# Early activation-table loads on the scalar engine through a small scratch tensor, and a separated store wait on the Pool engine

A Trainium2 kernel in raw Bass, reviewed for correctness before it was run.

## The reference

~~~python
import numpy as np
import jax
import jax.numpy as jnp
def _softmax(x, axis=-1):
    return jax.nn.softmax(x, axis=axis)
def _gelu(x):
    return jax.nn.gelu(x, approximate=True)
def _silu(x):
    return jax.nn.silu(x)
def _sigmoid(x):
    return jax.nn.sigmoid(x)
def _layernorm(x, axis=-1, eps=1e-05):
    m = jnp.mean(x, axis=axis, keepdims=True)
    v = jnp.var(x, axis=axis, keepdims=True)
    return (x - m) / jnp.sqrt(v + eps)
def _scatter_add(tgt, idx, src, axis=0):
    return tgt.at[idx].add(src)
def _segment_sum(src, seg, n):
    return jax.ops.segment_sum(src, seg, n)
kernel_name = 'mk_recurrent_d1_jaxref_r4_1a1044'
def setup_inputs(seed: int=0):
    np.random.seed(seed)
    _w = jnp.asarray
    def _L0_attn_setup():
        import jax, jax.numpy as jnp
        import numpy as np
        BASE_THETA = 0.5
        K_DOP = 0.2
        K_NOR = 0.15
        K_SERO = 0.1
        DIM = 256
        key = jax.random.key(seed)
        ks = jax.random.split(key, 9)
        scale = 1.0 / np.sqrt(DIM)
        x = jax.random.normal(ks[0], (2, 512, DIM), dtype=jnp.float32)
        Wq = jax.random.normal(ks[1], (DIM, DIM), dtype=jnp.float32) * scale
        bq = jnp.zeros((DIM,), dtype=jnp.float32)
        Wk = jax.random.normal(ks[2], (DIM, DIM), dtype=jnp.float32) * scale
        bk = jnp.zeros((DIM,), dtype=jnp.float32)
        Wv = jax.random.normal(ks[3], (DIM, DIM), dtype=jnp.float32) * scale
        bv = jnp.zeros((DIM,), dtype=jnp.float32)
        Wo = jax.random.normal(ks[4], (DIM, DIM), dtype=jnp.float32) * scale
        bo = jnp.zeros((DIM,), dtype=jnp.float32)
        return {'x': x, 'Wq': Wq, 'bq': bq, 'Wk': Wk, 'bk': bk, 'Wv': Wv, 'bv': bv, 'Wo': Wo, 'bo': bo}
    _L0_attn_in = _L0_attn_setup()
    def _L0_ffn_setup():
        import jax, jax.numpy as jnp
        import numpy as np
        B, S, D, E, H = (4, 512, 256, 8, 1024)
        key = jax.random.key(seed)
        ks = jax.random.split(key, 7)
        scale_d = 1.0 / np.sqrt(D)
        scale_h = 1.0 / np.sqrt(H)
        return {'x': jax.random.normal(ks[0], (B, S, D), dtype=jnp.float32), 'Wr': jax.random.uniform(ks[1], (D, E), jnp.float32, -scale_d, scale_d), 'br': jnp.zeros((E,), jnp.float32), 'W1': jax.random.uniform(ks[2], (E, D, H), jnp.float32, -scale_d, scale_d), 'b1': jax.random.uniform(ks[3], (E, H), jnp.float32, -scale_d, scale_d), 'W2': jax.random.uniform(ks[4], (E, H, D), jnp.float32, -scale_h, scale_h), 'b2': jax.random.uniform(ks[5], (E, D), jnp.float32, -scale_h, scale_h)}
    _L0_ffn_in = _L0_ffn_setup()
    _d = {'L0_attn_x': _L0_attn_in['x'], 'L0_attn_Wq': _L0_attn_in['Wq'], 'L0_attn_bq': _L0_attn_in['bq'], 'L0_attn_Wk': _L0_attn_in['Wk'], 'L0_attn_bk': _L0_attn_in['bk'], 'L0_attn_Wv': _L0_attn_in['Wv'], 'L0_attn_bv': _L0_attn_in['bv'], 'L0_attn_Wo': _L0_attn_in['Wo'], 'L0_attn_bo': _L0_attn_in['bo'], 'L0_ffn_Wr': _L0_ffn_in['Wr'], 'L0_ffn_br': _L0_ffn_in['br'], 'L0_ffn_W1': _L0_ffn_in['W1'], 'L0_ffn_b1': _L0_ffn_in['b1'], 'L0_ffn_W2': _L0_ffn_in['W2'], 'L0_ffn_b2': _L0_ffn_in['b2']}
    _x0 = _d['L0_attn_x']
    _d['L0_attn_x'] = jax.random.normal(jax.random.fold_in(jax.random.key(seed), 1), (4, 1024, 256), dtype=_x0.dtype)
    del _x0
    return _d
def reference(L0_attn_x, L0_attn_Wq, L0_attn_bq, L0_attn_Wk, L0_attn_bk, L0_attn_Wv, L0_attn_bv, L0_attn_Wo, L0_attn_bo, L0_ffn_Wr, L0_ffn_br, L0_ffn_W1, L0_ffn_b1, L0_ffn_W2, L0_ffn_b2):
    def _L0_attn_ref(x, Wq, bq, Wk, bk, Wv, bv, Wo, bo):
        import jax, jax.numpy as jnp
        import numpy as np
        BASE_THETA = 0.5
        K_DOP = 0.2
        K_NOR = 0.15
        K_SERO = 0.1
        DIM = 256
        q = jnp.einsum('bsd,ed->bse', x, Wq) + bq
        k = jnp.einsum('bsd,ed->bse', x, Wk) + bk
        v = jnp.einsum('bsd,ed->bse', x, Wv) + bv
        qk = jnp.einsum('bsd,btd->bst', q, k)
        theta = BASE_THETA + K_DOP * jax.nn.sigmoid(qk) + K_NOR * jnp.tanh(qk) + K_SERO * jax.nn.relu(qk)
        attn = jax.nn.softmax(theta, axis=-1)
        out = jnp.einsum('bst,btd->bsd', attn, v)
        return jnp.einsum('bsd,ed->bse', out, Wo) + bo
    def _L0_ffn_ref(x, Wr, br, W1, b1, W2, b2):
        import jax, jax.numpy as jnp
        import numpy as np
        B, S, D, E, H = (4, 512, 256, 8, 1024)
        route_logits = jnp.einsum('bsd,de->bse', x, Wr) + br
        routing_weights = jax.nn.softmax(route_logits, axis=-1)
        selected_expert = jnp.argmax(routing_weights, axis=-1)
        num_experts = W1.shape[0]
        out = jnp.zeros_like(x)
        for e in range(num_experts):
            h = jax.nn.gelu(jnp.einsum('bsd,dh->bsh', x, W1[e]) + b1[e], approximate=False)
            y = jnp.einsum('bsh,hd->bsd', h, W2[e]) + b2[e]
            out = jnp.where((selected_expert == e)[..., None], y, out)
        return out
    x = L0_attn_x
    xn = _layernorm(x, axis=-1)
    s = _L0_attn_ref(xn, L0_attn_Wq, L0_attn_bq, L0_attn_Wk, L0_attn_bk, L0_attn_Wv, L0_attn_bv, L0_attn_Wo, L0_attn_bo)
    g = _silu(_L0_ffn_ref(xn, L0_ffn_Wr, L0_ffn_br, L0_ffn_W1, L0_ffn_b1, L0_ffn_W2, L0_ffn_b2))
    x = x + s * g
    return x
_drawn_inputs = setup_inputs
def setup_inputs(seed=0):
    import zlib
    import numpy as np
    out = dict(_drawn_inputs(seed))
    spreads = {'L0_attn_bq': (0.0, 0.8),
     'L0_attn_bk': (0.0, 0.8),
     'L0_attn_bv': (0.0, 0.8),
     'L0_attn_bo': (0.0, 0.8),
     'L0_ffn_br': (0.0, 0.612)}
    factors = {'L0_attn_Wq': 4.104,
     'L0_attn_Wk': 3.927,
     'L0_attn_Wv': 3.808,
     'L0_attn_Wo': 3.193,
     'L0_ffn_Wr': 3.069,
     'L0_ffn_W1': 3.018,
     'L0_ffn_b1': 8.0,
     'L0_ffn_W2': 2.841,
     'L0_ffn_b2': 8.0}
    for name, (base, spread) in spreads.items():
        noise = np.random.default_rng([zlib.crc32(name.encode()), seed]).standard_normal(out[name].shape)
        drawn = base * np.exp(spread * noise) if base else spread * noise
        out[name] = jnp.asarray(drawn.astype(out[name].dtype))
    for name, factor in factors.items():
        out[name] = (out[name] * factor).astype(out[name].dtype)
    return out
~~~

## The kernel before

This version passed the check below.

Parts that the change does not touch are left out, as marked.

~~~python
from contextlib import ExitStack
import concourse.bass as bass
from concourse import mybir
P = 128
F32 = mybir.dt.float32
F32R = mybir.dt.float32r
I32 = mybir.dt.int32
ALU = mybir.AluOpType
ACT = mybir.ActivationFunctionType
X = mybir.AxisListType.X
LN_EPS = 1e-5
BASE_THETA, K_SIGMOID, K_TANH, K_RELU = 0.5, 0.2, 0.15, 0.1
def block_attention_moe(nc, x, Wq, bq, Wk, bk, Wv, bv, Wo, bo, Wr, br, W1, b1, W2, b2, out):
    B, S, D = x.shape
    E, _, H = W1.shape
    DC = D // P
    HC = H // P
    TPB = S // P
    NT = B * TPB
    MAX_TILES = NT + E - 1
    HALF = S // 2
    SM = E + 2
    VW = D + 2
    assert (P, DC, HALF) == (128, 2, 512) and TPB == 8
    x_rows = x.rearrange("b s d -> (b s) d")
    out_rows = out.rearrange("b s d -> (b s) d")
    sorted_x = nc.dram_tensor("sorted_x", ((MAX_TILES + 1) * P, D), F32, kind="Internal").ap()
    sorted_g = nc.dram_tensor("sorted_g", (MAX_TILES * P, D), F32, kind="Internal").ap()
    with ExitStack() as ctx:
        def sb(name, shape, dt=F32):
            return ctx.enter_context(nc.sbuf_tensor(name, shape, dt))
        def sem(name):
            return ctx.enter_context(nc.semaphore(name))
        ps = ctx.enter_context(nc.psum_tensor("ps", [P, 8, 512], F32))
        ident = sb("ident", [P, P])
        before = sb("before", [P, P])
        ones = sb("ones", [P, P])
        zeros = sb("zeros", [P, D])
        bias_rows = sb("bias_rows", [E * HC + 3 * DC, P])
        bias_cols = sb("bias_cols", [P, E * HC + 3 * DC])
        BQ, BK, BV = E * HC, E * HC + DC, E * HC + 2 * DC
        bo_row = sb("bo_row", [1, D])
        br_all = sb("br_all", [P, E])
        b2_all = sb("b2_all", [P, E * D])
        kappa = sb("kappa", [P, 1])
        r_col = sb("r_col", [P, DC])
        attn_const = sb("attn_const", [P, D])
        M_hi, M_lo = sb("M_hi", [P, DC, D], F32R), sb("M_lo", [P, DC, D], F32R)
        G_hi, G_lo = sb("G_hi", [P, DC, D], F32R), sb("G_lo", [P, DC, D], F32R)
        R_hi, R_lo = sb("R_hi", [P, DC, SM], F32R), sb("R_lo", [P, DC, SM], F32R)
        small_w = sb("small_w", [P, DC, SM])
        xn_all = sb("xn_all", [P, NT, D])
        xn_cur = sb("xn_cur", [P, TPB, D])
        xnT_hi, xnT_lo = sb("xnT_hi", [P, DC, S], F32R), sb("xnT_lo", [P, DC, S], F32R)
        stats = sb("stats", [P, TPB, 6])
        mean_var = sb("mean_var", [P, TPB, 2])
        std = sb("std", [P, TPB])
        rstd = sb("rstd", [P, TPB])
        logits = sb("logits", [P, E, NT])
        c_all = sb("c_all", [P, NT])
        slot_i = sb("slot_i", [P, NT], I32)
        first_tile = sb("first_tile", [P, E + 1], I32)
        qkvo_in, small_in, b2_in = sem("qkvo_in"), sem("small_in"), sem("b2_in")
        x_in = [sem(f"x_in{b}") for b in range(B)]
        x_ready = sem("x_ready")
        masks_ready, pool_step = sem("masks_ready"), sem("pool_step")
        dve_step = sem("dve_step")
        const_pe, const_act, const_dve = sem("const_pe"), sem("const_act"), sem("const_dve")
        zeros_ready, fill_done, tail_filled = sem("zeros_ready"), sem("fill_done"), sem("tail_filled")
        passed = sem("passed")
        var_ready, std_ready, ln_step = sem("var_ready"), sem("std_ready"), sem("ln_step")
        xn_ready, xn_kept = sem("xn_ready"), sem("xn_kept")
        lnT_done, lnT_hi, lnT_lo = sem("lnT_done"), sem("lnT_hi"), sem("lnT_lo")
        logits_done, logits_kept = sem("logits_done"), sem("logits_kept")
        onehot_ready, counts_done = sem("onehot_ready"), sem("counts_done")
        slots_ready, scattered = sem("slots_ready"), sem("scattered")
        w1_in, w2_in, w_split = sem("w1_in"), sem("w2_in"), sem("w_split")
        row_in, rowT_done, rowT_hi, rowT_ready = (sem("row_in"), sem("rowT_done"), sem("rowT_hi"),
                                                  sem("rowT_ready"))
        hid_done, gelu_done, hid_hi, hid_ready = (sem("hid_done"), sem("gelu_done"),
                                                  sem("hid_hi"), sem("hid_ready"))
        y_done, y_biased, y_tanh, g_ready, g_stored = (sem("y_done"), sem("y_biased"),
                                                       sem("y_tanh"), sem("g_ready"),
                                                       sem("g_stored"))
        cur_in = sem("cur_in")
        prep_done, prep_hi, prep_ready = sem("prep_done"), sem("prep_hi"), sem("prep_ready")
        c_ready = sem("c_ready")
        scores_done, acts_done = sem("scores_done"), sem("acts_done")
        mixed, theta_done, exp_done = sem("mixed"), sem("theta_done"), sem("exp_done")
        pT_done, pT_hi0, pT_hi1, pT_ready = (sem("pT_done"), sem("pT_hi0"), sem("pT_hi1"),
                                             sem("pT_ready"))
        pv_done, rden_ready, half_s_ready = sem("pv_done"), sem("rden_ready"), sem("half_s_ready")
        slot_ready = sem("slot_ready")
        g_in = [sem("g_in0"), sem("g_in1")]
        xt_in = [sem("xt_in0"), sem("xt_in1")]
        out_sent = [sem("out_sent0"), sem("out_sent1")]
        scaled, out_ready = sem("scaled"), sem("out_ready")
        wq_raw, wv_raw = sb("wq_raw", [P, DC, D]), sb("wv_raw", [P, DC, D])
        wk_raw = sb("wk_raw", [P, DC, D + 1])
        wo_raw, woT = sb("wo_raw", [P, DC, D]), sb("woT", [P, DC, D])
        bq_wide, bv_wide = sb("bq_wide", [P, DC, P]), sb("bv_wide", [P, DC, P])
        expert_id = sb("expert_id", [P, E, NT])
        keep_scan = sb("keep_scan", [P, E, NT])
        best = sb("best", [P, NT])
        tagged = sb("tagged", [P, E, NT])
        onehot = sb("onehot", [P, E, NT])
        totals = sb("totals", [P, E, NT])
        running = sb("running", [P, E, NT])
        slot_f = sb("slot_f", [P, NT])
        tiles_i = sb("tiles_i", [P, 2, E], I32)
        tiles_f = sb("tiles_f", [P, 3, E])
        with ExitStack() as experts:
            def ex(name, shape, dt=F32):
                return experts.enter_context(nc.sbuf_tensor(name, shape, dt))
            w1_raw, w2_raw = ex("w1_raw", [P, DC, H]), ex("w2_raw", [P, HC, D])
            row = ex("row", [P, D])
            w1_hi = [ex(f"w1_hi{i}", [P, DC, H], F32R) for i in range(2)]
            w1_lo = [ex(f"w1_lo{i}", [P, DC, H], F32R) for i in range(2)]
            w2_hi = [ex(f"w2_hi{i}", [P, HC, D], F32R) for i in range(2)]
            w2_lo = [ex(f"w2_lo{i}", [P, HC, D], F32R) for i in range(2)]
            rowT_h, rowT_l = ex("rowT_h", [P, DC, P], F32R), ex("rowT_l", [P, DC, P], F32R)
            hid = ex("hid", [P, HC, P])
            hid_h, hid_l = ex("hid_h", [P, HC, P], F32R), ex("hid_l", [P, HC, P], F32R)
            y_sb, y_t, g_sb = ex("y_sb", [P, D]), ex("y_t", [P, D]), ex("g_sb", [P, D])
        u_hi, u_lo = sb("u_hi", [P, DC, S], F32R), sb("u_lo", [P, DC, S], F32R)
        v_hi, v_lo = sb("v_hi", [P, TPB, VW], F32R), sb("v_lo", [P, TPB, VW], F32R)
        theta = sb("theta", [P, 2, S])
        tanh_s = sb("tanh_s", [P, S])
        relu_s = sb("relu_s", [P, S])
        neg_max = sb("neg_max", [P, 2, 2])
        pT_hi, pT_lo = sb("pT_hi", [P, TPB, P], F32R), sb("pT_lo", [P, TPB, P], F32R)
        c_cur = sb("c_cur", [P, 2, TPB])
        rden = sb("rden", [P, 2])
        half_s = sb("half_s", [P, 2, D])
        g_tile = sb("g_tile", [P, 2, D])
        x_tile = sb("x_tile", [P, 2, D])
        slot_cur = sb("slot_cur", [P, 2], I32)
        block = ctx.enter_context(nc.Block())
        b1_rows = b1.rearrange("e (c p) -> (e c) p", p=P)
        chunked = lambda w: w.rearrange("(c p) n -> p c n", p=P)
        S_BANK, PT_BANK, O_BANK = 0, 4, 6
        GROUPS = [(0, 4), (4, 6), (6, 8)]
        NG = len(GROUPS)
        HID_BANKS = [0, 1, 2, 3, 5, 7]
        HB = len(HID_BANKS)
        def hid_ps(j):
            return ps[:, HID_BANKS[j % HB], (j // HB) * P:(j // HB + 1) * P]
        JT, JU, JV = 4, 4, TPB
        JOBS = JT + JU + JV
        KA = K_SIGMOID / 2
        KT, KR = K_TANH / KA, K_RELU / KA
        def wait_apart(engine, semaphore, value):
            engine.wait_ge(semaphore, value)
            engine.sem_inc(passed, 1)
        @block.sync
        def _(sp):
            for b in range(B):
                sp.dma_start(xn_all[:, b * TPB:(b + 1) * TPB, :],
                             x_rows[b * S:(b + 1) * S, :].rearrange("(i p) d -> p i d", p=P)
                             ).then_inc(x_in[b], 16)
            sp.wait_ge(zeros_ready, 1)
            sp.dma_start(sorted_x.rearrange("(i p) d -> p i d", p=P),
                         zeros[:, :].rearrange("p (a d) -> p a d", a=1)
                         .to_broadcast([P, MAX_TILES + 1, D])).then_inc(fill_done, 16)
            sp.dma_start(sorted_g[NT * P:, :].rearrange("(i p) d -> p i d", p=P),
                         zeros[:, :].rearrange("p (a d) -> p a d", a=1)
                         .to_broadcast([P, MAX_TILES - NT, D])).then_inc(tail_filled, 16)
            sp.wait_ge(tail_filled, 16)
            sp.sem_inc(g_stored, 16)
            for b in range(B):
                sp.wait_ge(x_in[b], 16)
                sp.sem_inc(x_ready, 1)
            sp.wait_ge(scattered, 16 * NT)
            sp.wait_ge(slots_ready, 1)
            sp.dma_start(row[:, :], sorted_x[0:P, :]).then_inc(row_in, 16)
            with sp.Fori(0, E) as e:
                t0 = sp.value_load(first_tile[0:1, bass.ds(e, 1)], min_val=0, max_val=MAX_TILES - 1)
                t1 = sp.value_load(first_tile[0:1, bass.ds(e + 1, 1)], min_val=1, max_val=MAX_TILES)
                with sp.Fori(t0, t1) as t:
                    sp.wait_ge(rowT_done, t + 1)
                    sp.dma_start(row[:, :], sorted_x[bass.ds(t * P + P, P), :]).then_inc(row_in, 16)
                    sp.wait_ge(g_ready, t + 1)
                    sp.dma_start(sorted_g[bass.ds(t * P, P), :], g_sb[:, :]).then_inc(g_stored, 16)
            sp.wait_ge(xn_kept, B + 1)
            sp.dma_start(xn_cur[:, :, :], xn_all[:, 0:TPB, :]).then_inc(cur_in, 16)
            for j in range(2):
                sp.dma_start(x_tile[:, j, :], x_rows[j * P:(j + 1) * P, :]).then_inc(xt_in[j], 16)
            def batch(b, last):
                if not last:
                    sp.wait_ge(prep_done, b * JOBS + JT)
                    sp.dma_start(xn_cur[:, :, :], xn_all[:, bass.ds(b * TPB + TPB, TPB), :]
                                 ).then_inc(cur_in, 16)
                for j in range(TPB):
                    sp.wait_ge(out_ready, b * TPB + j + 1)
                    sp.dma_start(out_rows[bass.ds(b * S + j * P, P), :], g_tile[:, j % 2, :]
                                 ).then_inc(out_sent[j % 2], 16)
                    if not (last and j + 2 >= TPB):
                        sp.dma_start(x_tile[:, j % 2, :], x_rows[bass.ds(b * S + (j + 2) * P, P), :]
                                     ).then_inc(xt_in[j % 2], 16)
            with sp.Fori(0, B - 1) as b:
                batch(b, False)
            batch(B - 1, True)
            for j in range(2):
                sp.wait_ge(out_sent[j], 16 * NT // 2)
        @block.gpsimd
        def _(pool):
            nc.gpsimd.memset(zeros[:, :], 0.0).then_inc(zeros_ready, 1)
            nc.gpsimd.memset(ident[:, :], 0.0).then_inc(pool_step, 1)
            nc.gpsimd.memset(before[:, :], 1.0).then_inc(pool_step, 1)
            pool.wait_ge(pool_step, 2)
            nc.gpsimd.affine_select(out=ident[:, :], in_=ident[:, :], compare_op=ALU.not_equal, fill=1.0,
                                    base=0, pattern=[[-1, P]], channel_multiplier=1).then_inc(masks_ready, 1)
            nc.gpsimd.affine_select(out=before[:, :], in_=before[:, :], compare_op=ALU.is_gt, fill=0.0,
                                    base=0, pattern=[[1, P]], channel_multiplier=-1).then_inc(masks_ready, 1)
            nc.gpsimd.iota(expert_id[:, :, :], pattern=[[1, E], [0, NT]], base=0, channel_multiplier=0,
                           allow_small_or_imprecise_dtypes=True).then_inc(masks_ready, 1)
            pool.sem_inc(xn_kept, 1)
            with pool.Fori(0, B) as b:
                wait_apart(pool, xn_ready, b + 1)
                nc.gpsimd.tensor_copy(xn_all[:, bass.ds(b * TPB, TPB), :], xn_cur[:, :, :]).then_inc(xn_kept, 1)
            pool.wait_ge(fill_done, 16)
            pool.wait_ge(slots_ready, 1)
            pool.wait_ge(xn_kept, B + 1)
            for i in range(NT):
                pool.indirect_dma_start(sorted_x, bass.IndirectOffsetOnAxis(ap=slot_i[:, i:i + 1], axis=0),
                                        xn_all[:, i, :], None).then_inc(scattered, 16)
            def load_weights(e):
                pool.dma_start(w1_raw[:, :, :], W1[bass.ds(e, 1)].rearrange(
                    "a (c p) n -> p (a c) n", p=P)).then_inc(w1_in, 16)
                pool.dma_start(w2_raw[:, :, :], W2[bass.ds(e, 1)].rearrange(
                    "a (c p) n -> p (a c) n", p=P)).then_inc(w2_in, 16)
            def split_weights(e, par):
                wait_apart(pool, w1_in, e * 16 + 16)
                nc.gpsimd.tensor_copy(w1_hi[par][:, :, :], w1_raw[:, :, :]).then_inc(w_split, 1)
                pool.wait_ge(w_split, e * 4 + 1)
                nc.gpsimd.tensor_tensor(w1_lo[par][:, :, :], w1_raw[:, :, :],
                                        w1_hi[par][:, :, :].bitcast(F32), ALU.subtract).then_inc(w_split, 1)
                wait_apart(pool, w2_in, e * 16 + 16)
                nc.gpsimd.tensor_copy(w2_hi[par][:, :, :], w2_raw[:, :, :]).then_inc(w_split, 1)
                pool.wait_ge(w_split, e * 4 + 3)
                nc.gpsimd.tensor_tensor(w2_lo[par][:, :, :], w2_raw[:, :, :],
                                        w2_hi[par][:, :, :].bitcast(F32), ALU.subtract).then_inc(w_split, 1)
            for e in range(2):
                if e:
                    pool.wait_ge(w_split, e * 4)
                load_weights(e)
                split_weights(e, e)
            with pool.Fori(1, E // 2) as pair:
                for par in range(2):
                    e = pair * 2 + par
                    pool.wait_ge(w_split, e * 4)
                    load_weights(e)
                    tiles = pool.value_load(first_tile[0:1, bass.ds(e - 1, 1)], min_val=1, max_val=MAX_TILES)
                    pool.wait_ge(y_done, tiles)
                    split_weights(e, par)
            total = pool.value_load(first_tile[0:1, E:E + 1], min_val=E, max_val=MAX_TILES)
            pool.wait_ge(g_stored, total * 16 + 16)
            def gather(n, par):
                nc.gpsimd.tensor_copy(slot_cur[:, par:par + 1], slot_i[:, bass.ds(n, 1)]).then_inc(slot_ready, 1)
                wait_apart(pool, slot_ready, n + 1)
                pool.indirect_dma_start(g_tile[:, par, :], None, sorted_g,
                                        bass.IndirectOffsetOnAxis(ap=slot_cur[:, par:par + 1], axis=0)
                                        ).then_inc(g_in[par], 16)
            for n in range(2):
                gather(n, n)
            pool.sem_inc(scaled, 2)
            def batch(b, last):
                for j in range(TPB):
                    n, par = b * TPB + j, j % 2
                    turn = b * (TPB // 2) + j // 2 + 1
                    pool.wait_ge(half_s_ready, n + 1)
                    pool.wait_ge(g_in[par], turn * 16)
                    nc.gpsimd.tensor_tensor(g_tile[:, par, :], half_s[:, par, :], g_tile[:, par, :],
                                            ALU.mult).then_inc(scaled, 1)
                    pool.wait_ge(scaled, n + 3)
                    pool.wait_ge(xt_in[par], turn * 16)
                    nc.gpsimd.tensor_tensor(g_tile[:, par, :], g_tile[:, par, :], x_tile[:, par, :],
                                            ALU.add).then_inc(out_ready, 1)
                    if not (last and j + 2 >= TPB):
                        wait_apart(pool, out_sent[par], turn * 16)
                        gather(n + 2, par)
            with pool.Fori(0, B - 1) as b:
                batch(b, False)
            batch(B - 1, True)
        @block.scalar
        def _(act):
            for dst, src in ((wq_raw, Wq), (wk_raw, Wk), (wv_raw, Wv), (wo_raw, Wo)):
                act.dma_start(dst[:, :, 0:D], chunked(src)).then_inc(qkvo_in, 16)
            act.dma_start(bias_rows[0:E * HC, :], b1_rows).then_inc(small_in, 16)
            for first, src in ((BQ, bq), (BK, bk), (BV, bv)):
                act.dma_start(bias_rows[first:first + DC, :], src.rearrange("(c p) -> c p", p=P)).then_inc(small_in, 16)
            act.dma_start(bo_row[:, :], bo.rearrange("(a d) -> a d", a=1)).then_inc(small_in, 16)
            act.dma_start(br_all[:, :], br.rearrange("(a e) -> a e", a=1).to_broadcast([P, E])).then_inc(small_in, 16)
            act.dma_start(small_w[:, :, 0:E], chunked(Wr)).then_inc(small_in, 16)
            act.dma_start(b2_all[:, :], b2.rearrange("e (a d) -> a (e d)", a=1).to_broadcast([P, E * D])
                          ).then_inc(b2_in, 16)
            act.wait_ge(const_pe, 3)
            for m in range(DC):
                nc.scalar.activation(M_hi[:, m, :], ps[:, 2 + m, 0:D], ACT.Copy)
            nc.scalar.activation(G_hi[:, :, :], ps[:, 5, :].rearrange("p (m d) -> p m d", m=DC), ACT.Copy
                                 ).then_inc(const_act, 1)
            with act.Fori(0, B) as b:
                act.wait_ge(var_ready, b + 1)
                nc.scalar.activation(std[:, :], std[:, :], ACT.Sqrt).then_inc(std_ready, 1)
                for q in range(4):
                    act.wait_ge(lnT_done, b * 4 + q + 1)
                    nc.scalar.activation(xnT_hi[:, q // 2, (q % 2) * HALF:(q % 2 + 1) * HALF], ps[:, q, :],
                                         ACT.Copy).then_inc(lnT_hi, 1)
            def row_high(t):
                act.wait_ge(rowT_done, t + 1)
                nc.scalar.activation(rowT_h[:, :, :], ps[:, 4, 0:D].rearrange("p (c n) -> p c n", c=DC), ACT.Copy
                                     ).then_inc(rowT_hi, 1)
            act.wait_ge(slots_ready, 1)
            row_high(0)
            with act.Fori(0, E) as e:
                t0 = act.value_load(first_tile[0:1, bass.ds(e, 1)], min_val=0, max_val=MAX_TILES - 1)
                t1 = act.value_load(first_tile[0:1, bass.ds(e + 1, 1)], min_val=1, max_val=MAX_TILES)
                with act.Fori(t0, t1) as t:
                    for j in range(HC):
                        act.wait_ge(hid_done, t * HC + j + 1)
                        nc.scalar.activation(hid[:, j, :], hid_ps(j), ACT.Gelu,
                                             bias=bias_cols[:, bass.ds(e * HC + j, 1)]).then_inc(gelu_done, 1)
                    row_high(t + 1)
                    act.wait_ge(y_biased, t + 1)
                    nc.scalar.activation(y_t[:, :], y_sb[:, :], ACT.Tanh, scale=0.5).then_inc(y_tanh, 1)
            def high(n_batch, jobs):
                for q in jobs:
                    act.wait_ge(prep_done, n_batch * JOBS + q + 1)
                    if q < JT:
                        nc.scalar.activation(xnT_hi[:, q // 2, (q % 2) * HALF:(q % 2 + 1) * HALF], ps[:, q % 2, :],
                                             ACT.Copy).then_inc(prep_hi, 1)
                    elif q < JT + JU:
                        m, h = divmod(q - JT, 2)
                        nc.scalar.activation(u_hi[:, m, h * HALF:(h + 1) * HALF], ps[:, q % 2, :], ACT.Identity,
                                             bias=r_col[:, m:m + 1]).then_inc(prep_hi, 1)
                    else:
                        nc.scalar.activation(v_hi[:, q - JT - JU, 0:D], ps[:, q % 2, 0:D], ACT.Copy
                                             ).then_inc(prep_hi, 1)
            def tanhs(n, j, h):
                bank, cols = ps[:, S_BANK + 2 * (j % 2) + h, :], slice(h * HALF, (h + 1) * HALF)
                act.wait_ge(scores_done, n * 2 + h + 1)
                nc.scalar.activation(theta[:, j % 2, cols], bank, ACT.Tanh, bias=c_cur[:, 1, j:j + 1], scale=0.5)
                nc.scalar.activation(tanh_s[:, cols], bank, ACT.Tanh, bias=c_cur[:, 0, j:j + 1])
            def relu(j, h):
                nc.scalar.activation(relu_s[:, h * HALF:(h + 1) * HALF], ps[:, S_BANK + 2 * (j % 2) + h, :], ACT.Relu,
                                     bias=c_cur[:, 0, j:j + 1], scale=KR).then_inc(acts_done, 1)
            def exps(n, j):
                act.wait_ge(theta_done, n + 1)
                for h in range(2):
                    part = theta[:, j % 2, h * HALF:(h + 1) * HALF]
                    nc.scalar.activation(part, part, ACT.Exp, bias=neg_max[:, j % 2, 1:2], scale=-1.0
                                         ).then_inc(exp_done, 1)
            assert KR == 1.0
            def first_tile_acts(nb):
                act.wait_ge(c_ready, nb + 1)
                for h in range(2):
                    tanhs(nb * TPB, 0, h)
                    relu(0, h)
            def batch(b, last):
                for j in range(TPB):
                    n = b * TPB + j
                    if j + 1 < TPB:
                        tanhs(n + 1, j + 1, 0)
                    elif not last:
                        high(b + 1, range(0, JT))
                    act.wait_ge(pT_done, n * 2 + 2)
                    nc.scalar.activation(pT_hi[:, TPB // 2:, :], ps[:, PT_BANK + 1, :].rearrange(
                        "p (c n) -> p c n", n=P), ACT.Copy).then_inc(pT_hi1, 1)
                    if j + 1 < TPB:
                        relu(j + 1, 0)
                        tanhs(n + 1, j + 1, 1)
                        relu(j + 1, 1)
                        exps(n + 1, j + 1)
                    elif not last:
                        high(b + 1, range(JT, JOBS))
                        first_tile_acts(b + 1)
                        exps(n + 1, 0)
            high(0, range(JOBS))
            first_tile_acts(0)
            exps(0, 0)
            with act.Fori(0, B - 1) as b:
                batch(b, False)
            batch(B - 1, True)
        @block.tensor
        def _(pe):
            mm = nc.tensor.matmul
            def product(dst, a_hi, a_lo, b_hi, b_lo, first, last):
                mm(dst, a_hi, b_hi, start=first, stop=False)
                mm(dst, a_hi, b_lo, start=False, stop=False)
                return mm(dst, a_lo, b_hi, start=False, stop=last)
            pe.wait_ge(masks_ready, 1)
            pe.wait_ge(small_in, 16 * 7)
            nr = E * HC + 3 * DC
            nc.tensor.transpose(ps[:, 0, 0:nr], bias_rows[:, :], ident[0:nr, 0:nr]).then_inc(const_pe, 1)
            pe.wait_ge(qkvo_in, 16 * 4)
            for ec in range(DC):
                for fc in range(DC):
                    last = nc.tensor.transpose(ps[:, 1, ec * D + fc * P:ec * D + (fc + 1) * P],
                                               wo_raw[:, fc, ec * P:(ec + 1) * P], ident[:, :])
            last.then_inc(const_pe, 1)
            pe.wait_ge(const_dve, 1)
            for m in range(DC):
                for ec in range(DC):
                    mm(ps[:, 2 + m, 0:D + 1], wq_raw[:, ec, m * P:(m + 1) * P], wk_raw[:, ec, :],
                       start=ec == 0, stop=ec == DC - 1)
            for m in range(DC):
                for ec in range(DC):
                    mm(ps[:, 4, m:m + 1], wk_raw[:, ec, m * P:(m + 1) * P], bias_cols[:, BQ + ec:BQ + ec + 1],
                       start=ec == 0, stop=ec == DC - 1)
            for ec in range(DC):
                mm(ps[:, 4, DC:DC + 1], bq_wide[:, ec, :], bias_cols[:, BK + ec:BK + ec + 1],
                   start=ec == 0, stop=ec == DC - 1)
            for m in range(DC):
                for ec in range(DC):
                    mm(ps[:, 5, m * D:(m + 1) * D], wv_raw[:, ec, m * P:(m + 1) * P], woT[:, ec, :],
                       start=ec == 0, stop=ec == DC - 1)
            for ec in range(DC):
                mm(ps[:, 6, 0:D], bv_wide[:, ec, :], woT[:, ec, :], start=ec == 0, stop=False)
            mm(ps[:, 6, 0:D], ones[0:1, :], bo_row[:, :], start=False, stop=True).then_inc(const_pe, 1)
            pe.wait_ge(const_dve, 2)
            with pe.Fori(0, B) as b:
                pe.wait_ge(xn_ready, b + 1)
                for q in range(4):
                    k, i0 = q // 2, (q % 2) * 4
                    for i in range(4):
                        last = nc.tensor.transpose(ps[:, q, i * P:(i + 1) * P],
                                                   xn_cur[:, i0 + i, k * P:(k + 1) * P], ident[:, :])
                    last.then_inc(lnT_done, 1)
                pe.wait_ge(lnT_lo, b * 4 + 4)
                for i in range(TPB):
                    for k in range(DC):
                        cols = slice(i * P, (i + 1) * P)
                        last = product(ps[:, 4, i * SM:(i + 1) * SM], xnT_hi[:, k, cols], xnT_lo[:, k, cols],
                                       R_hi[:, k, :], R_lo[:, k, :], k == 0, k == DC - 1)
                last.then_inc(logits_done, 1)
            pe.wait_ge(onehot_ready, 1)
            pe.wait_ge(masks_ready, 3)
            oh = onehot[:, :, :].rearrange("p e i -> p (e i)")
            mm(ps[:, 5, 0:E * NT], before[:, :], oh, start=True, stop=True)
            mm(ps[:, 6, 0:E * NT], ones[:, :], oh, start=True, stop=True).then_inc(counts_done, 1)
            def turn_row(t):
                pe.wait_ge(row_in, t * 16 + 16)
                for k in range(DC):
                    last = nc.tensor.transpose(ps[:, 4, k * P:(k + 1) * P], row[:, k * P:(k + 1) * P], ident[:, :])
                last.then_inc(rowT_done, 1)
            pe.wait_ge(slots_ready, 1)
            turn_row(0)
            with pe.Fori(0, E // 2) as pair:
                for par in range(2):
                    e = pair * 2 + par
                    t0 = pe.value_load(first_tile[0:1, bass.ds(e, 1)], min_val=0, max_val=MAX_TILES - 1)
                    t1 = pe.value_load(first_tile[0:1, bass.ds(e + 1, 1)], min_val=1, max_val=MAX_TILES)
                    with pe.Fori(t0, t1) as t:
                        pe.wait_ge(w_split, e * 4 + 4)
                        pe.wait_ge(rowT_ready, t + 1)
                        for j in range(HC):
                            if j >= HB:
                                pe.wait_ge(gelu_done, t * HC + j - HB + 1)
                            for k in range(DC):
                                cols = slice(j * P, (j + 1) * P)
                                last = product(hid_ps(j),
                                               w1_hi[par][:, k, cols], w1_lo[par][:, k, cols],
                                               rowT_h[:, k, :], rowT_l[:, k, :], k == 0, k == DC - 1)
                            last.then_inc(hid_done, 1)
                        turn_row(t + 1)
                        for g, (j0, j1) in enumerate(GROUPS):
                            pe.wait_ge(hid_ready, t * NG + g + 1)
                            for j in range(j0, j1):
                                last = product(ps[:, 6, 0:D], hid_h[:, j, :], hid_l[:, j, :],
                                               w2_hi[par][:, j, :], w2_lo[par][:, j, :], j == 0, j == HC - 1)
                        last.then_inc(y_done, 1)
            def prepare(nb, jobs):
                for q in jobs:
                    if q == 0:
                        pe.wait_ge(cur_in, nb * 16 + 16)
                    if q >= 2:
                        pe.wait_ge(prep_ready, nb * JOBS + (max(q - 1, JT) if q >= JT else q - 1))
                    bank = ps[:, S_BANK + q % 2, :]
                    if q < JT:
                        k, i0 = q // 2, (q % 2) * 4
                        for i in range(4):
                            last = nc.tensor.transpose(bank[:, i * P:(i + 1) * P],
                                                       xn_cur[:, i0 + i, k * P:(k + 1) * P], ident[:, :])
                    elif q < JT + JU:
                        m, h = divmod(q - JT, 2)
                        for k in range(DC):
                            rows, cols = slice(m * P, (m + 1) * P), slice(h * HALF, (h + 1) * HALF)
                            last = product(bank, M_hi[:, k, rows], M_lo[:, k, rows],
                                           xnT_hi[:, k, cols], xnT_lo[:, k, cols], k == 0, k == DC - 1)
                    else:
                        i = q - JT - JU
                        for k in range(DC):
                            cols = slice(i * P, (i + 1) * P)
                            last = product(bank[:, 0:D], xnT_hi[:, k, cols], xnT_lo[:, k, cols],
                                           G_hi[:, k, :], G_lo[:, k, :], k == 0, k == DC - 1)
                    last.then_inc(prep_done, 1)
            def scores(n, j, h):
                for k in range(DC):
                    rows, cols = slice(j * P, (j + 1) * P), slice(h * HALF, (h + 1) * HALF)
                    last = product(ps[:, S_BANK + 2 * (j % 2) + h, :], u_hi[:, k, rows], u_lo[:, k, rows],
                                   xnT_hi[:, k, cols], xnT_lo[:, k, cols], k == 0, k == DC - 1)
# ... lines 502 to 539 left out
        def _(dve):
# ... lines 541 to 573 left out
            LN_STEPS = 3
# ... lines 575 to 642 left out
            with dve.Fori(0, E) as e:
                t0 = dve.value_load(first_tile[0:1, bass.ds(e, 1)], min_val=0, max_val=MAX_TILES - 1)
                t1 = dve.value_load(first_tile[0:1, bass.ds(e + 1, 1)], min_val=1, max_val=MAX_TILES)
                with dve.Fori(t0, t1) as t:
# ... lines 647 to 656 left out
                    dve.wait_ge(y_tanh, t + 1)
                    dve.wait_ge(g_stored, t * 16 + 16)
                    v.scalar_tensor_tensor(g_sb[:, :], y_t[:, :], 1.0, y_sb[:, :], ALU.add, ALU.mult
                                           ).then_inc(g_ready, 1)
# ... lines 661 to 736 left out
_INS = ['L0_attn_x', 'L0_attn_Wq', 'L0_attn_bq', 'L0_attn_Wk', 'L0_attn_bk', 'L0_attn_Wv', 'L0_attn_bv', 'L0_attn_Wo',
        'L0_attn_bo', 'L0_ffn_Wr', 'L0_ffn_br', 'L0_ffn_W1', 'L0_ffn_b1', 'L0_ffn_W2', 'L0_ffn_b2']
def kernel(**inputs):
# ... lines 740 to 745 left out
    for name in _INS:
        a = _np.ascontiguousarray(inputs[name])
        arrays[f"in_{name}_dram"] = a
        args.append(nc.dram_tensor(f"in_{name}_dram", a.shape, _mybir.dt.from_np(a.dtype), kind="ExternalInput").ap())
    shape = tuple(inputs['L0_attn_x'].shape)
    args.append(nc.dram_tensor("out_0_dram", shape, F32, kind="ExternalOutput").ap())
# ... lines 752 to 755 left out
~~~

## The change

The change takes activation-table switches off the critical path. The scalar engine runs a one-column Sqrt, Gelu and Exp on the zero tensor just before the phases that need those functions, so each table load overlaps a wait instead of delaying the first real activation. The results go to three separate columns of a scratch tensor `warm` that nothing reads. On the Pool engine the wait for all stored gate rows becomes an instruction of its own through `wait_apart`, as its neighbours already do.

~~~diff
--- before.py
+++ after.py
@@ -129,8 +129,9 @@
         relu_s = sb("relu_s", [P, S])
         neg_max = sb("neg_max", [P, 2, 2])
         pT_hi, pT_lo = sb("pT_hi", [P, TPB, P], F32R), sb("pT_lo", [P, TPB, P], F32R)
         c_cur = sb("c_cur", [P, 2, TPB])
+        warm = sb("warm", [P, 3])
         rden = sb("rden", [P, 2])
         half_s = sb("half_s", [P, 2, D])
         g_tile = sb("g_tile", [P, 2, D])
         x_tile = sb("x_tile", [P, 2, D])
@@ -253,9 +254,9 @@
                     tiles = pool.value_load(first_tile[0:1, bass.ds(e - 1, 1)], min_val=1, max_val=MAX_TILES)
                     pool.wait_ge(y_done, tiles)
                     split_weights(e, par)
             total = pool.value_load(first_tile[0:1, E:E + 1], min_val=E, max_val=MAX_TILES)
-            pool.wait_ge(g_stored, total * 16 + 16)
+            wait_apart(pool, g_stored, total * 16 + 16)
             def gather(n, par):
                 nc.gpsimd.tensor_copy(slot_cur[:, par:par + 1], slot_i[:, bass.ds(n, 1)]).then_inc(slot_ready, 1)
                 wait_apart(pool, slot_ready, n + 1)
                 pool.indirect_dma_start(g_tile[:, par, :], None, sorted_g,
@@ -293,8 +294,10 @@
             act.dma_start(br_all[:, :], br.rearrange("(a e) -> a e", a=1).to_broadcast([P, E])).then_inc(small_in, 16)
             act.dma_start(small_w[:, :, 0:E], chunked(Wr)).then_inc(small_in, 16)
             act.dma_start(b2_all[:, :], b2.rearrange("e (a d) -> a (e d)", a=1).to_broadcast([P, E * D])
                           ).then_inc(b2_in, 16)
+            act.wait_ge(zeros_ready, 1)
+            nc.scalar.activation(warm[:, 0:1], zeros[:, 0:1], ACT.Sqrt)
             act.wait_ge(const_pe, 3)
             for m in range(DC):
                 nc.scalar.activation(M_hi[:, m, :], ps[:, 2 + m, 0:D], ACT.Copy)
             nc.scalar.activation(G_hi[:, :, :], ps[:, 5, :].rearrange("p (m d) -> p m d", m=DC), ACT.Copy
@@ -309,8 +312,9 @@
             def row_high(t):
                 act.wait_ge(rowT_done, t + 1)
                 nc.scalar.activation(rowT_h[:, :, :], ps[:, 4, 0:D].rearrange("p (c n) -> p c n", c=DC), ACT.Copy
                                      ).then_inc(rowT_hi, 1)
+            nc.scalar.activation(warm[:, 1:2], zeros[:, 0:1], ACT.Gelu)
             act.wait_ge(slots_ready, 1)
             row_high(0)
             with act.Fori(0, E) as e:
                 t0 = act.value_load(first_tile[0:1, bass.ds(e, 1)], min_val=0, max_val=MAX_TILES - 1)
@@ -322,8 +326,9 @@
                                              bias=bias_cols[:, bass.ds(e * HC + j, 1)]).then_inc(gelu_done, 1)
                     row_high(t + 1)
                     act.wait_ge(y_biased, t + 1)
                     nc.scalar.activation(y_t[:, :], y_sb[:, :], ACT.Tanh, scale=0.5).then_inc(y_tanh, 1)
+            nc.scalar.activation(warm[:, 2:3], zeros[:, 0:1], ACT.Exp)
             def high(n_batch, jobs):
                 for q in jobs:
                     act.wait_ge(prep_done, n_batch * JOBS + q + 1)
                     if q < JT:
~~~

## The check

The check is the build for the chip, then a run in the instruction-level simulator with its race detector on. The run must end, and the outputs must be finite and agree with the reference within bounds. The ways it can end:

A. it passes
B. a data race: two accesses to the same memory (SBUF, PSUM or DRAM) that nothing orders, a PSUM bank conflict among them
C. a semaphore race: a wait that different increments can meet, or an increment or clear that is not ordered with a wait and can change what the wait sees
D. deadlock or hang: instructions wait on each other for ever, whether the build finds the cycle, the simulator stops, or the run times out
E. NaN or inf turns up in an output or on the way
F. wrong values: finite, but they differ from the reference by more than the check allows
G. a read of memory that was never written or still holds another tile's data, or an access out of bounds
H. the build refuses the kernel: no space, an operand or instruction that the hardware rules do not allow, or a check of the builder such as low-precision accumulation
I. the chip stops the program with an error

## The review, before the run

**Where `warm` lives (least trust).** `warm = sb("warm", [P, 3])` is allocated after `with ExitStack() as experts:` has closed, so it reuses expert memory. The overlay is necessary. The persistent tensors take about 100 KB per partition, the experts 100,352 B and the later tensors about 64 KB, and that sum exceeds the usable partition size in the Trainium skill's SBUF page.

Offsets from the start of the expert region, later tensors:
- `u_hi`, `u_lo` end at 16384.
- `v_hi`, `v_lo` (8256 each) end at 32896.
- `theta` ends at 41088, `tanh_s` and `relu_s` at 49280, `neg_max` at 49296.
- `pT_hi`, `pT_lo` end at 57488, `c_cur` at 57552.
- `warm` is 57552..57564.

Offsets of the expert tensors:
- `w1_raw`, `w2_raw`, `row` end at 17408.
- The two `w1_hi` and two `w1_lo` end at 50176.
- `w2_hi[0]` is 50176..58368.

So `warm` lies inside `w2_hi[0]`, near chunk 7, column 52. Padding each tensor to 32 or 64 bytes does not move it out.

**Each write to `warm` against users of `w2_hi[0]`.**
- Column 0 (Sqrt) precedes every `std_ready` increment in scalar order. Pool reaches `split_weights(0, 0)` only after `slots_ready`, whose chain needs `std_ready`. Ordered.
- Column 2 (Exp) follows the expert loop. The last `act.wait_ge(y_biased, t + 1)` follows PE's `y_done`, hence every PE read of `w2_hi[0]`. Pool's writes precede PE through `w_split`. Ordered.
- Column 1 (Gelu) stands after the last `lnT_hi` increment and before `act.wait_ge(slots_ready, 1)`. The scalar engine's next increment is `rowT_hi`, after that wait. `slots_ready` depends on the scalar engine only through `lnT_hi`, via `lnT_lo`, `logits_done`, `onehot_ready` and `counts_done`, and through earlier scalar work such as `std_ready`, so it cannot cover the Gelu.

Pool then waits on `fill_done`, `slots_ready`, `xn_kept`, `w1_in`, `w_split` and `w2_in`. None of these comes from the scalar engine after the Gelu. It then writes `w2_hi[par]` with `par = 0` and reads it back for `w2_lo`. The first `pool.wait_ge(y_done, tiles)` comes only for expert 2.

The Gelu write and Pool's write of the same bytes are therefore unordered. A late Gelu would put 0 into one weight column. By elapsed time it lands long before, since 32 scatters and two weight loads intervene, so the values should be right. An ordering-based detector reports it all the same. The engines are independent and only semaphores order them (the Trainium skill, Trainium Architecture — The Big Picture).

The other later tensors are first written only after the expert loop has been waited out. `warm` is the only one touched earlier.

**Checked and safe.**
- `zeros`: written once by Pool's memset. The scalar engine waits `zeros_ready >= 1` before its first read, and the DMAs only read it.
- Counts: no trip count changes. `zeros_ready` reaches 1 and is never consumed, so there is no new hang.
- `passed` gains one increment, and nothing shown waits on it.
- `wait_apart(pool, g_stored, total * 16 + 16)` keeps the value, made of 16 for the tail fill plus 16 per tile. The following `tensor_copy` stays behind the wait in Pool order.
- Shift of later tensors: `rden`, `half_s`, `g_tile`, `x_tile` and `slot_cur` move up a little, stay 4-byte aligned and overlay the same expert tensors as before.
- Space: the expert region sets the peak, so nothing grows.
- Numerics: sqrt(0), gelu(0) and exp(0) are finite, and `warm` is never read under its own name.
- Legality: `[P, 1]` fp32 SBUF to SBUF activations, with functions the kernel already uses.
- PSUM is untouched.

**Chances:** A 15%, B 77%, C 2%, D 1%, E 1%, F 2%, G 1%, H 1%, I 0%.

Forecast: B.

## The result

The version failed with a data race.

~~~text
RaceCondition: Single-core race (core 0)
WRITE(w2_hi0) without proper synchronization with prior op WRITE(warm) which is Activation instruction #37, but this WRITE is only synchronized with Activation instructions through #36.
Prior Instruction I-894 : ACT Activation out=[dt.float32@warm_set+1:[[3, 128], [1, 1]]] in=[dt.float32@zeros_set:[[256, 128], [1, 1]], 0, 1, 0] func=ActivationFunctionType.Gelu 
Current Instruction I-421 :  PL TensorCopy out=[dt.float32r@w2_hi0_set:[[2048, 128], [1, 2048]]] in=[dt.float32@w2_raw_set:[[2048, 128], [1, 2048]]]  update:S[w_split]++1
~~~

## The repair

A later version passed the same check. Against the failing version:

~~~diff
--- before.py
+++ after.py
@@ -30,18 +30,19 @@
         def sb(name, shape, dt=F32):
             return ctx.enter_context(nc.sbuf_tensor(name, shape, dt))
         def sem(name):
             return ctx.enter_context(nc.semaphore(name))
         ps = ctx.enter_context(nc.psum_tensor("ps", [P, 8, 512], F32))
         ident = sb("ident", [P, P])
         before = sb("before", [P, P])
         ones = sb("ones", [P, P])
         zeros = sb("zeros", [P, D])
+        warm = sb("warm", [P, 3])
         bias_rows = sb("bias_rows", [E * HC + 3 * DC, P])
         bias_cols = sb("bias_cols", [P, E * HC + 3 * DC])
         BQ, BK, BV = E * HC, E * HC + DC, E * HC + 2 * DC
         bo_row = sb("bo_row", [1, D])
         br_all = sb("br_all", [P, E])
         b2_all = sb("b2_all", [P, E * D])
         kappa = sb("kappa", [P, 1])
         r_col = sb("r_col", [P, DC])
         attn_const = sb("attn_const", [P, D])
@@ -124,19 +125,18 @@
             y_sb, y_t, g_sb = ex("y_sb", [P, D]), ex("y_t", [P, D]), ex("g_sb", [P, D])
         u_hi, u_lo = sb("u_hi", [P, DC, S], F32R), sb("u_lo", [P, DC, S], F32R)
         v_hi, v_lo = sb("v_hi", [P, TPB, VW], F32R), sb("v_lo", [P, TPB, VW], F32R)
         theta = sb("theta", [P, 2, S])
         tanh_s = sb("tanh_s", [P, S])
         relu_s = sb("relu_s", [P, S])
         neg_max = sb("neg_max", [P, 2, 2])
         pT_hi, pT_lo = sb("pT_hi", [P, TPB, P], F32R), sb("pT_lo", [P, TPB, P], F32R)
         c_cur = sb("c_cur", [P, 2, TPB])
-        warm = sb("warm", [P, 3])
         rden = sb("rden", [P, 2])
         half_s = sb("half_s", [P, 2, D])
         g_tile = sb("g_tile", [P, 2, D])
         x_tile = sb("x_tile", [P, 2, D])
         slot_cur = sb("slot_cur", [P, 2], I32)
         block = ctx.enter_context(nc.Block())
         b1_rows = b1.rearrange("e (c p) -> (e c) p", p=P)
         chunked = lambda w: w.rearrange("(c p) n -> p c n", p=P)
         S_BANK, PT_BANK, O_BANK = 0, 4, 6
~~~

## Which parts matter

Each of these was run through the same check:

- only the part of the repair at lines 39 to 39 (from `bias_rows = sb("bias_rows", [E * HC + 3 * DC, P])`) of the failing version: was refused by the build ("ValueError: Tensor name 'warm' already used (TensorDebugInfo(tensor_name='warm', format='NC', shape=VecI64([128, 3]))) /   line 758, in kernel: block_attention_moe(nc, *args) /   line 134, in block_attention_moe: warm = sb("warm", [P, 3])")

## Why

**The lines.** Two lines cause the race together: the place where `warm` is allocated and the place where the Gelu is issued.

`warm = sb("warm", [P, 3])` stands after `with ExitStack() as experts:` has closed, so its bytes come from freed expert memory. By declared sizes, without padding, `w2_hi[0]` covers bytes 50176 to 58368 of that region and `warm` covers 57552 to 57564. The message confirms the overlap: a write of `w2_hi0` meets a write of `warm`.

`nc.scalar.activation(warm[:, 1:2], zeros[:, 0:1], ACT.Gelu)` comes after the layer-norm loop and before `act.wait_ge(slots_ready, 1)`. The message prints `warm_set+1` with `ActivationFunctionType.Gelu`, which is this line.

**The order that is missing.** Pool's first write of `w2_hi[0]` is in `split_weights(0, 0)`. Before it, Pool waits on `pool_step`, `xn_ready`, `fill_done`, `slots_ready`, `xn_kept`, `w1_in`, `w_split` and `w2_in`. The scalar engine's latest contribution to these is its last `.then_inc(lnT_hi, 1)`, by way of the logits and slot counts. The Gelu follows that increment and carries none of its own. The scalar engine's next increment is `rowT_hi`, after its own wait for `slots_ready`.

The tool's numbers fit. The scalar stream issues 12 DMAs, then the Sqrt into `warm`, two `M_hi` copies and one `G_hi` copy, then four trips of five activations. That is 12 + 4 + 20 = 36 instructions, so the Gelu is #37. The Pool copy is synchronized "only … through #36", the last `lnT_hi` activation.

Only expert 0's copy can be the one reported. For later experts that use parity 0, Pool first passes `pool.wait_ge(y_done, tiles)` with at least one tile. PE reaches `y_done` only after `pe.wait_ge(gelu_done, ...)`, which the scalar engine raises after the Gelu.

**The repair.** The new declaration after `zeros` gives `warm` memory held for the whole kernel, allocated before the expert scope opens. No expert tensor can alias it. This is a cure: the two accesses no longer touch the same bytes.

Deleting the old declaration is the other half of the move. The run with only the new declaration was refused because `warm` was already used, so that part cannot stand alone; it says nothing about the race. The deletion alone was not run.

The three warm-up activations and `wait_apart(pool, g_stored, total * 16 + 16)` are unchanged in the version that passed, so they are not faults in themselves.

**Not settled.** The tool stopped at one race. The Sqrt column is covered by "through #36". That the Exp column was ordered at the old address rests on reading the code, partly through `y_biased`, whose increment is not printed. Another repair would be a semaphore raised by the Gelu and awaited by Pool before its first split (not run).

## On a chip

Harm is possible but unlikely: if the Gelu landed after Pool's copy, gelu(0) = 0 would replace one output column of one 128-row chunk of expert 0's `w2_hi[0]`, and if it landed after the subtraction as well, `w2_lo` could not make up for it. The Trainium skill's page "Trainium Architecture — The Big Picture" says that engines synchronize only through semaphores, so nothing rules this out. In the code, though, the logits, the slot counts and the weight loads all come before the copy, and no run shown puts the Gelu late.

## The review in hindsight

The review was right in letter and cause. The deciding step was to work out byte offsets for a tensor declared after the expert scope, which put `warm` in `w2_hi[0]`, and then to test each of the three writes separately against that tensor's users. For the Gelu it found that "`slots_ready` depends on the scalar engine only through `lnT_hi`" and earlier scalar work, and that the Gelu stands after the last of those increments. The tool's "through #36" says the same thing.

It also kept apart what elapsed time suggests, that the values should be right, and what semaphores guarantee, and so did not let the likely timing close the suspicion.

One small reservation: the clearance of the Exp column relies on `y_biased` following `y_done`, and the increment of `y_biased` is in lines not printed. The review states that link as a fact. No run shown tests that column at its old address.

## What to carry to other kernels

When a scratch tensor is added to a kernel that reuses memory between phases, find which earlier tensors share its bytes, even when the scratch is never read. A dead write can still race with live data at the same address. An instruction moved ahead of a wait is covered for another engine only by an increment on the instruction itself or on a later instruction of its own engine that completes after it (a bare semaphore increment may fire sooner), so list those increments and see whether the other engine waits on one, directly or through a chain of semaphores, before it touches the bytes. If the scratch is written across phases, allocate it outside the reused region.
